# A change to a kernel

A Trainium2 kernel in raw Bass. Each change is traced through the code before it is run; then its result is given, and at the end why.

## The reference

~~~python
import numpy as np
import jax
import jax.numpy as jnp
def _softmax(x, axis=-1):
    return jax.nn.softmax(x, axis=axis)
def _gelu(x):
    return jax.nn.gelu(x, approximate=True)
def _silu(x):
    return jax.nn.silu(x)
def _sigmoid(x):
    return jax.nn.sigmoid(x)
def _layernorm(x, axis=-1, eps=1e-05):
    m = jnp.mean(x, axis=axis, keepdims=True)
    v = jnp.var(x, axis=axis, keepdims=True)
    return (x - m) / jnp.sqrt(v + eps)
def _scatter_add(tgt, idx, src, axis=0):
    return tgt.at[idx].add(src)
def _segment_sum(src, seg, n):
    return jax.ops.segment_sum(src, seg, n)
kernel_name = 'mk_cond_resid_d1_seqx_r2_4806c4'
def setup_inputs(seed: int=0):
    np.random.seed(seed)
    _w = jnp.asarray
    def _rec_inputs():
        import jax
        import jax.numpy as jnp
        _rk = jax.random.key(seed)
        x = 0.000341 + 1 * jax.random.normal(jax.random.fold_in(_rk, 1), (4, 1024, 512), jnp.float32)
        _lenS = 1024 - jax.random.randint(jax.random.fold_in(_rk, 7), (4,), 0, max(1, 1024 // 4) + 1, jnp.int32)
        _lenS2 = 1024 - jax.random.randint(jax.random.fold_in(_rk, 8), (4,), 0, max(1, 1024 // 4) + 1, jnp.int32)
        cond_512 = -0.003599 + 1.01223 * jax.random.normal(jax.random.fold_in(_rk, 11), (4, 256), jnp.float32)
        return (x, cond_512)
    x, cond_512 = _rec_inputs()
    def _L0_cond_setup():
        import jax, jax.numpy as jnp
        import numpy as np
        B, L, D = (8, 1024, 512)
        key = jax.random.key(seed)
        k0, k1, k2, k3 = jax.random.split(key, 4)
        hidden0 = jax.random.normal(k0, (B, D // 2), dtype=jnp.float32)
        hidden1 = jax.random.normal(k1, (B, D // 2), dtype=jnp.float32)
        x = jax.random.normal(k2, (B, L, D), dtype=jnp.float32)
        W = jax.random.normal(k3, (3 * D, D), dtype=jnp.float32) * (1.0 / np.sqrt(3 * D))
        b = jnp.zeros((D,), dtype=jnp.float32)
        return {'hidden0': hidden0, 'hidden1': hidden1, 'x': x, 'W': W, 'b': b}
    _L0_cond_all = _L0_cond_setup()
    _L0_cond_in = {k: v for k, v in _L0_cond_all.items() if k in ('W', 'b')}
    del _L0_cond_all
    return {'x': x, 'cond_512': cond_512, 'L0_cond_W': _L0_cond_in['W'], 'L0_cond_b': _L0_cond_in['b']}
def reference(x, cond_512, L0_cond_W, L0_cond_b):
    import jax
    import jax.numpy as jnp
    def _L0_cond_ref(hidden0, hidden1, x, W, b):
        import jax, jax.numpy as jnp
        import numpy as np
        B, L, D = (8, 1024, 512)
        hidden = jnp.concatenate([hidden0, hidden1], axis=-1)
        x_mean = jnp.mean(x, axis=1, keepdims=True)
        ones_L = jnp.ones((1, L, 1), dtype=x.dtype)
        fused = jnp.concatenate([x, x_mean * ones_L, hidden[:, None, :] * ones_L], axis=-1)
        relation = jax.nn.relu(jnp.einsum('bld,do->blo', fused, W) + b)
        return relation
    x = x + _L0_cond_ref(cond_512, cond_512, x, L0_cond_W, L0_cond_b)
    return x
_drawn_inputs = setup_inputs
def setup_inputs(seed=0):
    import zlib
    import numpy as np
    out = dict(_drawn_inputs(seed))
    spreads = {'L0_cond_b': (0.0, 0.1)}
    factors = {}
    for name, (base, spread) in spreads.items():
        noise = np.random.default_rng([zlib.crc32(name.encode()), seed]).standard_normal(out[name].shape)
        drawn = base * np.exp(spread * noise) if base else spread * noise
        out[name] = jnp.asarray(drawn.astype(out[name].dtype))
    for name, factor in factors.items():
        out[name] = (out[name] * factor).astype(out[name].dtype)
    return out
~~~

## The kernel

This version passes the check below.

~~~python
from contextlib import ExitStack
import concourse.bass as bass
from concourse import mybir
F32 = mybir.dt.float32
F32R = mybir.dt.float32r
BF16 = mybir.dt.bfloat16
ALU = mybir.AluOpType
ACT = mybir.ActivationFunctionType
P = 128
Q = 32
NQ = P // Q
ORDER = (0, 2, 1, 3)
LOW, HIGH = (0, 1), (2, 3)
NL = 512
HL = NL // 2
LB = NL // Q
XT_BANKS = 2
Y_BANKS = 4
SLOTS = 4
RELU_RING = 8
BACK_RING = 4
WARM = 14
def build(nc, x, cond, w, bvec, out):
    B, L, D = x.shape
    C = cond.shape[1]
    NK = D // P
    H = L // NL
    G = B * H
    CK = C // P
    LAST = G - 1
    assert D == NK * P and D == NQ * NK * Q and H == 2 and w.shape == (3 * D, D) and 2 * C == D
    assert B == 4 and NK % XT_BANKS == 0 and NK == Y_BANKS == BACK_RING and RELU_RING == H * NK
    pieces = [(0, l, HL, k) for l in (0, HL) for k in range(NK)]
    pieces += [(g, 0, NL, k) for g in range(1, G) for k in range(NK)]
    def pieces_to(g):
        return NK * g + NK * (g > 0 if isinstance(g, int) else 1)
    tiles = [(g, t) for g in range(LAST) for t in range(NK)]
    SAVED = H * NK
    def steps_of_x(n, ahead):
        return 1 if SLOTS <= n // NK + ahead < G else 0
    xv = x.rearrange("b (h lb lm) (j e) -> (b h) j lm lb e", h=H, lm=Q, j=NQ)
    ov = out.rearrange("b (h lb lm) (j e) -> (b h) j lm lb e", h=H, lm=Q, j=NQ)
    NR = NL // P
    x_rows = x.rearrange("b (h r p) o -> (b h) p r o", h=H, p=P)
    out_rows = out.rearrange("b (h r p) o -> (b h) p r o", h=H, p=P)
    wv = w[0:2 * D, :].rearrange("(s j k m) o -> s j m k o", s=2, j=NQ, m=Q)
    w3v = w[2 * D:3 * D, :].rearrange("(r p k) o -> r p k o", r=2, k=CK)
    cv = cond.rearrange("b (j e) -> j b e", j=NQ)
    bias_line = nc.dram_tensor("bias_line", [D], F32).ap()
    def by_tile(rows):
        return rows.rearrange("p (j t m) -> p t j m", j=NQ, t=NK)
    def as_tiles(rows):
        return rows.rearrange("p t (j m) -> p t j m", j=NQ)
    with ExitStack() as ctx:
        def sb(name, shape, dt=F32):
            return ctx.enter_context(nc.sbuf_tensor(name, shape, dt))
        def psum(name, shape):
            return ctx.enter_context(nc.psum_tensor(name, shape, F32))
        def sem(name):
            return ctx.enter_context(nc.semaphore(name))
        xa = sb("xa", [P, G, LB, P])
        w1 = sb("w1", [P, NK, D])
        w2 = sb("w2", [P, NK, D])
        w3 = sb("w3", [P, 2, CK, D])
        w3sum = sb("w3sum", [P, CK, D])
        w2x = sb("w2x", [P, D])
        ones = sb("ones", [P, Q])
        w1h = sb("w1h", [P, NK, NK, P], F32R)
        w1l = sb("w1l", [P, NK, NK, P], F32R)
        xh = sb("xh", [P, SLOTS, NK, NL], F32R)
        xl = sb("xl", [P, SLOTS, NK, NL], F32R)
        relu_t = sb("relu_t", [P, RELU_RING, NL])
        back = sb("back", [P, BACK_RING, LB, Q])
        cond_c = sb("cond_c", [P, Q, CK])
        cond_t = sb("cond_t", [P, CK, Q])
        b_row = sb("b_row", [P, P])
        xsum = sb("xsum", [P, G + 1, NK])
        bsum = sb("bsum", [P, NK])
        last_bias = sb("last_bias", [P, D])
        const_row = sb("const_row", [P, P])
        bias_row = sb("bias_row", [P, P])
        bias = sb("bias", [P, B, NK, Q])
        warm = sb("warm", [P, NL], BF16)
        act_warm = sb("act_warm", [P, 1])
        ps_xt = psum("ps_xt", [P, XT_BANKS, NL])
        ps_y = psum("ps_y", [P, Y_BANKS, NL])
        ps_const = psum("ps_const", [P, NL])
        ps_mean = psum("ps_mean", [P, NL])
        x0_landed = [sem(f"x0_landed{h}") for h in range(2)]
        x_landed = [sem(f"x_landed{g}") for g in range(G)]
        w1_landed = [sem(f"w1_landed{k}") for k in range(NK - 1)]
        w2_landed, w3_landed = sem("w2_landed"), sem("w3_landed")
        cond_landed, b_landed = sem("cond_landed"), sem("b_landed")
        stored = sem("stored")
        warm_zeroed, cond_zeroed, ones_set = sem("warm_zeroed"), sem("cond_zeroed"), sem("ones_set")
        w1h_ready, w1l_ready, w3_added = sem("w1h_ready"), sem("w1l_ready"), sem("w3_added")
        cond_spread, const_summed, const_ready = sem("cond_spread"), sem("const_summed"), sem("const_ready")
        halves_summed, bsum_ready = sem("halves_summed"), sem("bsum_ready")
        w2x_step = sem("w2x_step")
        mean_done, bias_summed, bias_ready = sem("mean_done"), sem("bias_summed"), sem("bias_ready")
        xt_ready, xh_ready, xl_ready = sem("xt_ready"), sem("xh_ready"), sem("xl_ready")
        y_ready, y_saved, relu_done = sem("y_ready"), sem("y_saved"), sem("relu_done")
        turned_back, added = sem("turned_back"), sem("added")
        last_x_landed = sem("last_x_landed")
        bias_stored, last_bias_landed = sem("bias_stored"), sem("last_bias_landed")
        last_biased, last_added = sem("last_biased"), sem("last_added")
        def load_x0(eng, half, quadrants):
            lbs = slice(half * LB // 2, (half + 1) * LB // 2)
            for j in quadrants:
                eng.dma_start(xa[Q * j:Q * j + Q, 0, lbs], xv[0, j, :, lbs]).then_inc(x0_landed[half], 16)
        def load_x(eng, g, quadrants):
            for j in quadrants:
                eng.dma_start(xa[Q * j:Q * j + Q, g], xv[g, j]).then_inc(x_landed[g], 16)
        def load_w1(eng, first, end, quadrants):
            for j in quadrants:
                eng.dma_start(w1[Q * j:Q * j + Q, first:end], wv[0, j, :, first:end]).then_inc(w1_landed[first], 16)
        def load_w2(eng, quadrants):
            for j in quadrants:
                eng.dma_start(w2[Q * j:Q * j + Q], wv[1, j]).then_inc(w2_landed, 16)
        last_x = w3[:].rearrange("p r k o -> p (r k) o")
        def store_last(eng, r, cols, added_steps):
            eng.wait_ge(last_added, added_steps)
            eng.dma_start(out_rows[LAST, :, r, cols], last_x[:, r, cols]).then_inc(stored, 16)
        block = ctx.enter_context(nc.Block())
        @block.sync
        def _(sp):
            load_x0(sp, 0, LOW)
            load_w1(sp, 0, 1, LOW)
            load_w1(sp, 1, 2, LOW)
            load_w1(sp, 2, NK, LOW)
            load_x0(sp, 1, LOW)
            sp.wait_ge(cond_zeroed, 1)
            for j in range(NQ):
                sp.dma_start(cond_c[Q * j:Q * j + B], cv[j].rearrange("b (m k) -> b m k", k=CK)).then_inc(cond_landed, 16)
            load_x(sp, 1, ORDER)
            load_x(sp, 2, ORDER)
            for r in range(2):
                sp.dma_start(w3[:, r], w3v[r]).then_inc(w3_landed, 16)
            load_w2(sp, ORDER)
            for j in range(NQ):
                sp.dma_start(b_row[Q * j:Q * j + Q], bvec[P * j:P * j + P].partition_broadcast(Q)).then_inc(b_landed, 16)
            for g in range(3, G):
                load_x(sp, g, ORDER)
            sp.wait_ge(w3_added, 1)
            for r in range(NR):
                sp.dma_start(last_x[:, r], x_rows[LAST, :, r]).then_inc(last_x_landed, 16)
            for g in range(LAST):
                if g == LAST - 1:
                    sp.wait_ge(bias_summed, B)
                    for j in range(NQ):
                        sp.dma_start(bias_line[P * j:P * j + P], bias_row[Q * j + B - 1]).then_inc(bias_stored, 16)
                    sp.wait_ge(bias_stored, 16 * NQ)
                    sp.dma_start(last_bias[:], bias_line.partition_broadcast(P)).then_inc(last_bias_landed, 16)
                sp.wait_ge(added, NK * (g + 1))
                for j in ORDER:
                    sp.dma_start(ov[g, j], xa[Q * j:Q * j + Q, g]).then_inc(stored, 16)
            for r in range(NR - 1):
                store_last(sp, r, slice(0, D), r + 1)
            store_last(sp, NR - 1, slice(D // 2, D), NR + 1)
            sp.wait_ge(stored, 16 * (NQ * LAST + NR + 1))
        @block.gpsimd
        def _(pool):
            nc.gpsimd.memset(cond_c[:], 0.0).then_inc(cond_zeroed, 1)
            for k in range(NK):
                pool.wait_ge(w1_landed[min(k, NK - 2)], 16 * NQ)
                pool.wait_ge(w1h_ready, k + 1)
                nc.gpsimd.tensor_tensor(as_tiles(w1l[:, k]), by_tile(w1[:, k]), as_tiles(w1h[:, k]),
                                        ALU.subtract).then_inc(w1l_ready, 1)
            def residual(g, t, n):
                pool.wait_ge(turned_back, n)
                rows = xa[:, g, :, Q * t:Q * t + Q]
                nc.gpsimd.tensor_tensor(rows, rows, back[:, t], ALU.add).then_inc(added, 1)
            pool.wait_ge(w3_landed, 16 * 2)
            nc.gpsimd.tensor_tensor(w3sum[:], w3[:, 0], w3[:, 1], ALU.add).then_inc(w3_added, 1)
            with pool.Fori(0, LAST) as g:
                for t in range(NK):
                    residual(g, t, NK * g + t + 1)
        @block.scalar
        def _(act):
            load_x0(act, 0, HIGH)
            act.wait_ge(ones_set, 1)
            nc.scalar.activation(act_warm[:], ones[:, 0:1], ACT.Relu)
            load_w1(act, 0, 1, HIGH)
            load_w1(act, 1, 2, HIGH)
            load_w1(act, 2, NK, HIGH)
            load_x0(act, 1, HIGH)
            def w1_high(k):
                act.wait_ge(w1_landed[min(k, NK - 2)], 16 * NQ)
                nc.scalar.activation(as_tiles(w1h[:, k]), by_tile(w1[:, k]), ACT.Copy).then_inc(w1h_ready, 1)
            def x_high(n):
                g, l, nl, k = pieces[n]
                part = g + 1 if g else l // HL
                act.wait_ge(xt_ready, n + 1)
                nc.scalar.activation(xh[:, g % SLOTS, k, l:l + nl], ps_xt[:, n % XT_BANKS, 0:nl], ACT.Copy,
                                     accum_out=xsum[:, part, k:k + 1]).then_inc(xh_ready, 1)
            def save(n):
                act.wait_ge(y_ready, n + 1)
                nc.scalar.activation(relu_t[:, n % RELU_RING], ps_y[:, n % Y_BANKS], ACT.Copy).then_inc(y_saved, 1)
            def relu(n):
                g, t = tiles[n]
                products, slot = ps_y[:, t], n % RELU_RING
                if n < SAVED:
                    act.wait_ge(y_saved, n + 1)
                    products = relu_t[:, slot]
                else:
                    act.wait_ge(y_ready, n + 1)
                    act.wait_ge(turned_back, n + 1 - RELU_RING)
                if n % (H * NK) == 0:
                    act.wait_ge(bias_ready, g // H + 1)
                nc.scalar.activation(relu_t[:, slot], products, ACT.Relu,
                                     bias=bias[:, g // H, t, g // H:g // H + 1]).then_inc(relu_done, 1)
            x_high(0)
            x_high(1)
            w1_high(0)
            w1_high(1)
            for k in range(2, NK):
                x_high(k)
                w1_high(k)
            for n in range(NK, pieces_to(H) - 2):
                x_high(n)
            save(0)
            x_high(pieces_to(H) - 2)
            x_high(pieces_to(H) - 1)
            for n in range(1, NK):
                save(n)
            n_x = pieces_to(H)
            x_high(n_x)
            x_high(n_x + 1)
            save(NK)
            x_high(n_x + 2)
            x_high(n_x + 3)
            for n in range(NK + 1, SAVED):
                save(n)
            n_x += NK
            assert n_x + NK == pieces_to(SLOTS)
            for n in range(len(tiles)):
                relu(n)
                for _n in range(1 if n < NK else steps_of_x(n, 2)):
                    x_high(n_x)
                    n_x += 1
            store_last(act, NR - 1, slice(0, D // 2), NR)
        @block.vector
        def _(dve):
            def turn_x(n):
                g, l, nl, k = pieces[n]
                if k == 0:
                    if g == 0:
                        dve.wait_ge(x0_landed[l // HL], 16 * NQ)
                    else:
                        dve.wait_ge(x_landed[g], 16 * NQ)
                if n >= XT_BANKS:
                    dve.wait_ge(xl_ready, n + 1 - XT_BANKS)
                nc.vector.transpose(ps_xt[:, n % XT_BANKS, 0:nl],
                                    xa[:, g, l // Q:(l + nl) // Q, Q * k:Q * k + Q]).then_inc(xt_ready, 1)
            def x_low(n):
                g, l, nl, k = pieces[n]
                dve.wait_ge(xh_ready, n + 1)
                nc.vector.tensor_tensor(xl[:, g % SLOTS, k, l:l + nl], ps_xt[:, n % XT_BANKS, 0:nl],
                                        xh[:, g % SLOTS, k, l:l + nl], ALU.subtract).then_inc(xl_ready, 1)
            def turn_back(n):
                dve.wait_ge(relu_done, n + 1)
                if n >= BACK_RING:
                    dve.wait_ge(added, n + 1 - BACK_RING)
                nc.vector.transpose(back[:, n % BACK_RING], relu_t[:, n % RELU_RING].rearrange("p (lb om) -> p lb om", om=Q)
                                    ).then_inc(turned_back, 1)
            def mean_terms(b):
                if b == 0:
                    nc.vector.tensor_tensor(xsum[:, 1], xsum[:, 0], xsum[:, 1], ALU.add).then_inc(halves_summed, 1)
                    dve.wait_ge(w2_landed, 16 * NQ)
                    dve.wait_ge(halves_summed, 1)
                else:
                    dve.wait_ge(mean_done, b)
                    dve.wait_ge(w2x_step, NK * b)
                nc.vector.tensor_tensor(bsum[:], xsum[:, H * b + 1], xsum[:, H * b + 2], ALU.add).then_inc(bsum_ready, 1)
                dve.wait_ge(bsum_ready, b + 1)
                nc.vector.tensor_scalar(w2x[:], w2[:, 0], bsum[:, 0:1], None, ALU.mult).then_inc(w2x_step, 1)
                for k in range(1, NK):
                    dve.wait_ge(w2x_step, NK * b + k)
                    nc.vector.scalar_tensor_tensor(out=w2x[:], in0=w2[:, k], scalar=bsum[:, k:k + 1], in1=w2x[:],
                                                   op0=ALU.mult, op1=ALU.add).then_inc(w2x_step, 1)
            def last_rows(step, r, y, cols):
                biased = relu_t[:, NK + r, cols]
                dve.wait_ge(y_ready, NK * LAST + step)
                nc.vector.tensor_tensor(biased, y, last_bias[:, cols], ALU.add).then_inc(last_biased, 1)
                dve.wait_ge(last_biased, step)
                nc.vector.scalar_tensor_tensor(out=last_x[:, r, cols], in0=biased, scalar=0.0, in1=last_x[:, r, cols],
                                               op0=ALU.max, op1=ALU.add).then_inc(last_added, 1)
            def sum_bias(b):
                dve.wait_ge(mean_done, b + 1)
                nc.vector.scalar_tensor_tensor(out=bias_row[:], in0=ps_mean[:, 0:P], scalar=1.0 / L, in1=const_row[:],
                                               op0=ALU.mult, op1=ALU.add).then_inc(bias_summed, 1)
                dve.wait_ge(bias_summed, b + 1)
                nc.vector.transpose(bias[:, b], bias_row[:].rearrange("p (t b) -> p t b", b=Q)).then_inc(bias_ready, 1)
            def turn_and_split(first, end):
                for n in range(first, end):
                    early = n + 1 < end and pieces[n + 1][3] > 0
                    if early:
                        turn_x(n + 1)
                    x_low(n)
                    if n + 1 < end and not early:
                        turn_x(n + 1)
            nc.vector.memset(warm[:], 0.0).then_inc(warm_zeroed, 1)
            nc.vector.memset(ones[:], 1.0).then_inc(ones_set, 1)
            turn_x(0)
            turn_and_split(0, pieces_to(1))
            dve.wait_ge(cond_landed, 16 * NQ)
            nc.vector.transpose(cond_t[:], cond_c[:].rearrange("p m k -> p k m")).then_inc(cond_spread, 1)
            turn_x(pieces_to(1))
            turn_and_split(pieces_to(1), pieces_to(H))
            turn_x(pieces_to(H))
            turn_and_split(pieces_to(H), pieces_to(H + 1))
            mean_terms(0)
            dve.wait_ge(const_summed, 1)
            dve.wait_ge(b_landed, 16 * NQ)
            nc.vector.tensor_tensor(const_row[:], ps_const[:, 0:P], b_row[:], ALU.add).then_inc(const_ready, 1)
            dve.wait_ge(const_ready, 1)
            sum_bias(0)
            turn_x(pieces_to(H + 1))
            turn_and_split(pieces_to(H + 1), pieces_to(SLOTS))
            mean_terms(1)
            n_x = pieces_to(SLOTS)
            for n in range(len(tiles)):
                if n == 1:
                    sum_bias(1)
                elif n == NK * (H + 1):
                    sum_bias(2)
                elif n == NK * H * (B - 1):
                    sum_bias(B - 1)
                turn_back(n)
                for _n in range(steps_of_x(n, 3)):
                    if n % NK == 0:
                        turn_x(n_x)
                    if n % NK < NK - 1:
                        turn_x(n_x + 1)
                    x_low(n_x)
                    n_x += 1
                if n // NK + SLOTS - 1 < G and n // NK > 0 and n // NK % H == 0 and n % NK == NK - 1:
                    mean_terms(n // NK // H + 1)
            dve.wait_ge(last_bias_landed, 16)
            dve.wait_ge(last_x_landed, 16 * NR)
            for r in range(NR - 1):
                last_rows(r + 1, r, ps_y[:, r].rearrange("p (t j m) -> p j t m", t=NK, j=NQ), slice(0, D))
            for half in range(2):
                last_rows(NR + half, NR - 1, ps_y[:, (NR - 1) * (1 - half), 0:D // 2], slice(half * D // 2, (half + 1) * D // 2))
        @block.tensor
        def _(pe):
            pe.wait_ge(warm_zeroed, 1)
            for _n in range(WARM):
                nc.tensor.matmul(ps_mean[:], warm[:, 0:P], warm[:], start=True, stop=True)
            def mm(t, ls, lhs, rhs, start=False, stop=False):
                return nc.tensor.matmul(ps_y[:, t, ls], lhs, rhs, start=start, stop=stop, skip_group_check=True)
            def product(slot, k, t, ls=slice(0, NL)):
                mm(t, ls, w1h[:, k, t], xh[:, slot, k, ls], start=(k == 0))
                mm(t, ls, w1h[:, k, t], xl[:, slot, k, ls])
                return mm(t, ls, w1l[:, k, t], xh[:, slot, k, ls], stop=(k == NK - 1))
            def tile(g, slot, t):
                for k in range(NK):
                    if t == 0:
                        pe.wait_ge(xl_ready, pieces_to(g) + k + 1)
                    last = product(slot, k, t)
                last.then_inc(y_ready, 1)
            def mean_bias(b):
                pe.wait_ge(w2x_step, NK * b + NK)
                for j in range(NQ):
                    last = nc.tensor.matmul(ps_mean[Q * j:Q * j + Q, 0:P], ones[:, 0:Q], w2x[:, P * j:P * j + P], start=True, stop=True)
                last.then_inc(mean_done, 1)
            def group0_low(half, k):
                ls = slice(half * HL, (half + 1) * HL)
                if half == 0:
                    pe.wait_ge(w1l_ready, k + 1)
                for t in range(NK):
                    mm(t, ls, w1l[:, k, t], xh[:, 0, k, ls])
            for half in range(2):
                ls = slice(half * HL, (half + 1) * HL)
                for k in range(NK):
                    pe.wait_ge(xh_ready, NK * half + k + 1)
                    if half == 0:
                        pe.wait_ge(w1h_ready, k + 1)
                    if half == 1 and k == NK - 1:
                        pe.wait_ge(xl_ready, NK * H)
                        for t in range(NK):
                            mm(t, ls, w1h[:, k, t], xh[:, 0, k, ls])
                            mm(t, ls, w1h[:, k, t], xl[:, 0, k, ls])
                            mm(t, ls, w1l[:, k, t], xh[:, 0, k, ls], stop=True).then_inc(y_ready, 1)
                        break
                    for t in range(NK):
                        mm(t, ls, w1h[:, k, t], xh[:, 0, k, ls], start=(half == 0 and k == 0))
                    pe.wait_ge(xl_ready, NK * half + k + 1)
                    for t in range(NK):
                        mm(t, ls, w1h[:, k, t], xl[:, 0, k, ls])
                    if half == 0 and k > 0:
                        group0_low(half, k - 1)
                    elif half == 1:
                        group0_low(half, k)
                if half == 0:
                    group0_low(half, NK - 1)
            for t in range(NK):
                pe.wait_ge(y_saved, t + 1)
                tile(1, 1, t)
            pe.wait_ge(cond_spread, 1)
            pe.wait_ge(w3_added, 1)
            for j in range(NQ):
                for k in range(CK):
                    last = nc.tensor.matmul(ps_const[Q * j:Q * j + Q, 0:P], cond_t[:, k], w3sum[:, k, P * j:P * j + P],
                                            start=(k == 0), stop=(k == CK - 1))
            last.then_inc(const_summed, 1)
            mean_bias(0)
            for t in range(NK):
                pe.wait_ge(y_saved, NK + t + 1)
                for k in range(NK):
                    if t == 0:
                        pe.wait_ge(xl_ready, pieces_to(H) + k + 1)
                    if t == NK - 1 and k == NK // 2:
                        pe.wait_ge(bias_ready, 1)
                        mean_bias(1)
                    last = product(H % SLOTS, k, t)
                last.then_inc(y_ready, 1)
            with pe.Fori(1, B - 1) as b:
                for t in range(NK):
                    pe.wait_ge(relu_done, NK * H * b + t + 1)
                    tile(H * b + 1, (H * b + 1) % SLOTS, t)
                for t in range(NK):
                    pe.wait_ge(relu_done, NK * (H * b + 1) + t + 1)
                    tile(H * b + H, (H * b + H) % SLOTS, t)
                    if t == 2:
                        pe.wait_ge(bias_ready, b + 1)
                        mean_bias(b + 1)
            def last_product(y, k, r, cols_h, cols_l, start, stop):
                rows = slice(P * r, P * r + P)
                slot = LAST % SLOTS
                nc.tensor.matmul(y, xh[:, slot, k, rows], cols_h, start=start, stop=False, skip_group_check=True)
                nc.tensor.matmul(y, xh[:, slot, k, rows], cols_l, start=False, stop=False, skip_group_check=True)
                return nc.tensor.matmul(y, xl[:, slot, k, rows], cols_h, start=False, stop=stop, skip_group_check=True)
            for r in range(NR - 1):
                pe.wait_ge(relu_done, NK * (LAST - 1) + r + 1)
                for k in range(NK):
                    if r == 0:
                        pe.wait_ge(xl_ready, pieces_to(LAST) + k + 1)
                    last = last_product(ps_y[:, r], k, r, w1h[:, k], w1l[:, k], k == 0, k == NK - 1)
                last.then_inc(y_ready, 1)
            for half in range(2):
                if half == 0:
                    pe.wait_ge(relu_done, NK * LAST)
                else:
                    pe.wait_ge(last_biased, 1)
                y = ps_y[:, (NR - 1) * (1 - half), 0:D // 2]
                for k in range(NK):
                    js = slice(half * NQ // 2, (half + 1) * NQ // 2)
                    cols_h = w1h[:, k].rearrange("p t (j m) -> p j t m", j=NQ)[:, js]
                    cols_l = w1l[:, k].rearrange("p t (j m) -> p j t m", j=NQ)[:, js]
                    last = last_product(y, k, NR - 1, cols_h, cols_l, k == 0, k == NK - 1)
                last.then_inc(y_ready, 1)
_INS = ['x', 'cond_512', 'L0_cond_W', 'L0_cond_b']
_OUTS = [((4, 1024, 512), 'float32')]
def kernel(**inputs):
    import numpy as _np
    import concourse.bacc as _bacc
    from concourse import mybir as _mybir
    from concourse.bass_utils import run_bass_kernel_spmd as _run
    nc = _bacc.Bacc("TRN2", target_bir_lowering=False, num_devices=1)
    arrays, args = {}, []
    for name in _INS:
        a = _np.ascontiguousarray(inputs[name])
        arrays[f"in_{name}_dram"] = a
        args.append(nc.dram_tensor(f"in_{name}_dram", a.shape, _mybir.dt.from_np(a.dtype), kind="ExternalInput").ap())
    for i, (shape, dtype) in enumerate(_OUTS):
        dt = _mybir.dt.from_np(_np.dtype(dtype))
        args.append(nc.dram_tensor(f"out_{i}_dram", shape, dt, kind="ExternalOutput").ap())
    build(nc, *args)
    r = _run(nc, [arrays], core_ids=[0])
    return r.results[0]["out_0_dram"]
~~~

## The check

Each version is built for the chip and then run in the instruction-level simulator with its race detector on. The run must end, and the outputs must be finite and agree with the reference within bounds. A version can fail by a data race, a semaphore race, a deadlock, NaN or inf, wrong values, a read of memory that it has not written, or a refusal by the build. The simulator fills memory that was never written with NaN and refuses most reads of bytes that still belong to an earlier tile. The race detector takes semaphore waits and drains, with what follows from them, as order. Queue order serves between TensorE's matmuls and transposes, except in the row-tile case below; on another engine it does not order a compute instruction's write after an earlier compute instruction's read, whatever the distance. It also counts as data races, when nothing orders them, two engines on one PSUM bank and 32-partition quadrant, reads included; two matmuls from different row tiles of one tiling mode into one bank and quadrant; and two Pool instructions in which different Q7 cores both read or both write the same 16 partitions, the cores being counted from each operand's start partition. A wait on an engine's compute instruction covers its earlier compute instructions. Most reads of SBUF or PSUM bytes last written under another tensor's name are refused, padding included.

## Change 1, to the kernel above

~~~diff
--- before.py
+++ after.py
@@ -77,6 +77,9 @@
         xsum = sb("xsum", [P, G + 1, NK])
         bsum = sb("bsum", [P, NK])
         last_bias = sb("last_bias", [P, D])
+        two_rows = sb("two_rows", [P, P])
+        two_rows_r = sb("two_rows_r", [P, P], F32R)
+        last_hl = sb("last_hl", [P, D // 2], F32R)
         const_row = sb("const_row", [P, P])
         bias_row = sb("bias_row", [P, P])
         bias = sb("bias", [P, B, NK, Q])
@@ -104,6 +107,8 @@
         last_x_landed = sem("last_x_landed")
         bias_stored, last_bias_landed = sem("bias_stored"), sem("last_bias_landed")
         last_biased, last_added = sem("last_biased"), sem("last_added")
+        rows_zeroed, rows_set, rows_ready = sem("rows_zeroed"), sem("rows_set"), sem("rows_ready")
+        last_hi_ready, last_hl_ready = sem("last_hi_ready"), sem("last_hl_ready")
         def load_x0(eng, half, quadrants):
             lbs = slice(half * LB // 2, (half + 1) * LB // 2)
             for j in quadrants:
@@ -145,7 +150,7 @@
             for r in range(NR):
                 sp.dma_start(last_x[:, r], x_rows[LAST, :, r]).then_inc(last_x_landed, 16)
             for g in range(LAST):
-                if g == LAST - 1:
+                if g == LAST - 2:
                     sp.wait_ge(bias_summed, B)
                     for j in range(NQ):
                         sp.dma_start(bias_line[P * j:P * j + P], bias_row[Q * j + B - 1]).then_inc(bias_stored, 16)
@@ -161,6 +166,10 @@
         @block.gpsimd
         def _(pool):
             nc.gpsimd.memset(cond_c[:], 0.0).then_inc(cond_zeroed, 1)
+            nc.gpsimd.memset(two_rows[:], 0.0).then_inc(rows_zeroed, 1)
+            pool.wait_ge(rows_zeroed, 1)
+            for p in (0, P // 2):
+                nc.gpsimd.memset(two_rows[p:p + 1], 1.0).then_inc(rows_set, 1)
             for k in range(NK):
                 pool.wait_ge(w1_landed[min(k, NK - 2)], 16 * NQ)
                 pool.wait_ge(w1h_ready, k + 1)
@@ -238,6 +247,10 @@
                 for _n in range(1 if n < NK else steps_of_x(n, 2)):
                     x_high(n_x)
                     n_x += 1
+            act.wait_ge(rows_set, 2)
+            nc.scalar.activation(two_rows_r[:], two_rows[:], ACT.Copy).then_inc(rows_ready, 1)
+            act.wait_ge(last_bias_landed, 16)
+            nc.scalar.activation(last_hl[:], last_bias[:, D // 2:D], ACT.Copy).then_inc(last_hi_ready, 1)
             store_last(act, NR - 1, slice(0, D // 2), NR)
         @block.vector
         def _(dve):
@@ -340,8 +353,14 @@
             dve.wait_ge(last_x_landed, 16 * NR)
             for r in range(NR - 1):
                 last_rows(r + 1, r, ps_y[:, r].rearrange("p (t j m) -> p j t m", t=NK, j=NQ), slice(0, D))
-            for half in range(2):
-                last_rows(NR + half, NR - 1, ps_y[:, (NR - 1) * (1 - half), 0:D // 2], slice(half * D // 2, (half + 1) * D // 2))
+            low = slice(P // 2, P)
+            dve.wait_ge(last_hi_ready, 1)
+            nc.vector.tensor_tensor(last_hl[low], last_bias[low, D // 2:D], last_hl[low], ALU.subtract).then_inc(last_hl_ready, 1)
+            last_rows(NR, NR - 1, ps_y[:, NR - 1, 0:D // 2], slice(0, D // 2))
+            dve.wait_ge(y_ready, NK * LAST + NR + 1)
+            rest = last_x[:, NR - 1, D // 2:D]
+            nc.vector.scalar_tensor_tensor(out=rest, in0=ps_y[:, 0, 0:D // 2], scalar=0.0, in1=rest,
+                                           op0=ALU.max, op1=ALU.add).then_inc(last_added, 1)
         @block.tensor
         def _(pe):
             pe.wait_ge(warm_zeroed, 1)
@@ -444,11 +463,15 @@
                 else:
                     pe.wait_ge(last_biased, 1)
                 y = ps_y[:, (NR - 1) * (1 - half), 0:D // 2]
+                if half == 1:
+                    pe.wait_ge(rows_ready, 1)
+                    pe.wait_ge(last_hl_ready, 1)
+                    nc.tensor.matmul(y, two_rows_r[:], last_hl[:], start=True, stop=False, skip_group_check=True)
                 for k in range(NK):
                     js = slice(half * NQ // 2, (half + 1) * NQ // 2)
                     cols_h = w1h[:, k].rearrange("p t (j m) -> p j t m", j=NQ)[:, js]
                     cols_l = w1l[:, k].rearrange("p t (j m) -> p j t m", j=NQ)[:, js]
-                    last = last_product(y, k, NR - 1, cols_h, cols_l, k == 0, k == NK - 1)
+                    last = last_product(y, k, NR - 1, cols_h, cols_l, k == 0 and half == 0, k == NK - 1)
                 last.then_inc(y_ready, 1)
 _INS = ['x', 'cond_512', 'L0_cond_W', 'L0_cond_b']
 _OUTS = [((4, 1024, 512), 'float32')]
~~~

### Trace

1. Hunks in order, with NK=4, G=8, LAST=7, B=4, NR=4.
- New SBUF tensors `two_rows` [128,128] F32, `two_rows_r` [128,128] F32R, `last_hl` [128,256] F32R.
- New semaphores `rows_zeroed`, `rows_set`, `rows_ready`, `last_hi_ready`, `last_hl_ready`.
- SP: the bias round trip (`bias_row` to `bias_line` to `last_bias`) moves from g==6 to g==5.
- Pool: memset of `two_rows` to 0, a wait, then memsets of partitions 0 and 64 to 1.
- ACT: copies into `two_rows_r` and `last_hl` before `store_last`.
- DVE: subtract on `last_hl[64:128]`; the last half reads `ps_y[:, 0, 0:256]` with no bias add.
- PE: a seed matmul with `start=True` into bank 0 for half 1; the products of that half lose `start`.

2. Space. The additions are 512+512+1024 = 2048 bytes per partition. Existing bytes: xa 65536, w1 8192, w2 8192, w3 8192, w3sum 4096, w2x 2048, ones 128, w1h 8192, w1l 8192, xh 32768, xl 32768, relu_t 16384, back 8192. That makes 202880. Small ones: cond_c 256, cond_t 256, b_row 512, xsum 144, bsum 16, last_bias 2048, const_row 512, bias_row 512, bias 2048, warm 1024, act_warm 4, together 7332. Old total 210212, new total 212260. The Trainium skill, "SBUF — State Buffer", gives 224 KiB active less a 16 KiB descriptor scratch, about 208 KiB. The margin is about 550 bytes before alignment padding. Nearly all sizes are multiples of 128; only xsum, bsum and act_warm could pad, by under 250 bytes together at 128-byte alignment. It fits, narrowly. Semaphores number about 50 of the 256 on the core, of which some are reserved.

3. The moved SP block: can it deadlock? At g==5, SP has waited `added >= 20` and issued stores 0..4, then waits `bias_summed >= 4`. `sum_bias(3)` runs on DVE at n == NK*H*(B-1) = 24, before `turn_back(24)`. DVE reaching n=24 needs `relu_done >= 24`, `added >= 20` (turn_back(23) waits 24-4) and `mean_done >= 4`. All x loads on SP were issued earlier. No engine except SP waits on `stored`. The delayed store of g=5 is needed by nobody: `xa[:, 5]` is not reused. After the block SP waits `added >= 24` and `added >= 28` as before. No cycle forms through SP.

4. Does `bias_row` stay valid? Increments of `bias_summed`: sum_bias(0), (1) at n=1, (2) at n=12, (3) at n=24; the value 4 comes only from the last. No later write to `bias_row` exists, and the transpose that follows only reads. The DMA read is ordered by `sp.wait_ge(bias_summed, B)`. `last_bias` has the DMA as sole writer; readers wait `last_bias_landed >= 16`, now on both DVE and ACT, and one DMA alone raises it.

5. Pool memsets. The zero fill of all 128 partitions is followed by `pool.wait_ge(rows_zeroed, 1)`, so both row writes come after it. The two row memsets have no wait between them. The check counts two Pool instructions in which different cores both write the same 16 partitions. The first writes partition 0 (block 0-15), the second partition 64 (block 64-79). Counted from each start partition both use core 0, and the blocks differ, so there is neither overlap nor a second core on one block. The neighbours need the same test: `memset(cond_c)` and `memset(two_rows)` both start at partition 0 over 128 partitions, so each block has the same core in both. The following subtract for `w1l[:, 0]` writes all partitions from 0: block 64-79 is written by core 4 there and by relative core 0 in the memset at p=64, in different tensors. Is that pair ordered? The subtract waits `w1_landed` and `w1h_ready`, neither of which follows `rows_set`. If the rule goes by partitions whatever the bytes, this is a race; if it needs shared bytes, it is none. The check lists this case apart from ordinary overlap ("both read or both write the same 16 partitions"), and its including read-read pairs fits a rule about partitions. Memset 2 and the subtract are adjacent Pool instructions. The Trainium skill, "GPSIMD Engine Reference", says consecutive Pool instructions are no barrier between cores, though its measured hazard concerns data another core wrote. In the passing code every Pool operand starts at partition 0, so it never exercises this case. The suspicion stays open: block 64-79 is written by core 0 and then core 4 with no wait.

6. `rows_set >= 2` needs both increments, so ACT's read of `two_rows` is ordered after both. Start partitions 0 and 64 are quadrant starts. `two_rows_r` is fully written by ACT, and PE waits `rows_ready >= 1`.

7. `last_hl`. ACT writes all 128 partitions; DVE waits `last_hi_ready` and rewrites 64..127 in place, both inputs starting at partition 64, one quadrant. PE waits `last_hl_ready`, which follows the ACT write through DVE. Both writers output F32R, matching the matmul operand.

8. Deadlock among ACT, DVE and PE? ACT's new waits come after relu(27); `last_bias_landed` depends only on step 3. DVE waits `last_hi_ready` after rows 0..2, which need `y_ready` 29..31 from PE, needing only `relu_done`. PE half 1 waits `last_biased >= 1` and `last_hl_ready`, both produced before DVE waits `y_ready >= 32` and 33. Each wait has its producer upstream.

9. Bank 0 reuse. The seed matmul overwrites `ps_y[:, 0, 0:256]`; DVE's read of row 0 is covered by `pe.wait_ge(last_biased, 1)`. DVE reads bank 3 at `y_ready >= 32` while PE writes bank 0, different banks. The final read waits `y_ready >= 28+4+1 = 33`, raised by the last matmul of half 1.

10. Values. The seed gives out[m,n] = last_hl[0,n] + last_hl[64,n] = hi + (bias - hi) for all m, since rows 0 and 64 of `two_rows_r` are ones. The Trainium skill, "PSUM — Partial Sum Buffer", says the first matmul clears the bank's bits and sets those it writes, so the twelve later matmuls add. Their columns run j=2,3, t, m, which is 256..511 in natural order, matching `last_bias[:, 256:512]`. `last_added` counts 1..3, 4, 5; ACT waits 4, SP waits 5, as the stores need.

11. Weighing. Values, semaphore counts, PSUM use and liveness close. Space fits by about 550 bytes. The one open item is step 5: `memset(two_rows[64:65])` counted as core 0 on partitions 64-79, next to full-width Pool writes by core 4. The earlier zero fill is ordered by `rows_zeroed`, which leaves the `w1l` subtract, in another tensor. No byte is shared between them, and the measured hazard concerns shared data. The forecast is a pass, the riskiest access on shared bytes being that row memset over the zero fill, closed by `pool.wait_ge(rows_zeroed, 1)`; a data race report from the partition rule is the main alternative.

Verdict before the run: it passes the check (chance of passing: 62 in 100).

### Result

The version failed with a data race.

~~~text
RaceCondition: Serialization hazard (Pool instruction with Q7 core 0 writing SBUF partitions 64-79 then Pool instruction with Q7 core 4 writing SBUF partitions 64-79): the earlier instruction is Pool instruction #8 and engine Pool is only synchronized with Pool instructions through #6 when the current instruction issues; two Q7 cores both reading, or both writing, the same 16 SBUF partitions at the same time can corrupt data and hang the Pool engine (seen on trn2 hardware). Make the Pool engine wait for the earlier instruction's completion before it issues the current one.
Earlier instruction:
I-167 :  PL Memset out=[dt.float32@two_rows_set+8192:[[128, 1], [1, 128]]] mode=Const constant=1065353216  update:S[rows_set]++1
Current instruction:
I-170 :  PL TensorTensor wait:S[w1h_ready]>=1 out=[dt.float32r@w1l_set:[[2048, 128], [1, 512]]] in=[dt.float32@w1_set:[[2048, 128], [32, 4], [128, 4], [1, 32]], dt.float32r@w1h_set:[[2048, 128], [1, 512]]] op=AluOpType.subtract  update:S[w1l_ready]++1
~~~

## Trying a fix

Step 5 found this fault. Pool instruction #8 is `memset(two_rows[64:65])`, core 0 on partitions 64-79; the first `w1l` subtract, I-170, uses core 4 there, synchronized only through #6. Pool must wait for `rows_set` at 2 before that subtract.

~~~diff
--- before.py
+++ after.py
@@ -171,4 +171,5 @@
             for p in (0, P // 2):
                 nc.gpsimd.memset(two_rows[p:p + 1], 1.0).then_inc(rows_set, 1)
+            pool.wait_ge(rows_set, 2)
             for k in range(NK):
                 pool.wait_ge(w1_landed[min(k, NK - 2)], 16 * NQ)
~~~

The wait covers both row memsets before any `w1l` subtract issues, and every later Pool operand starts at partition 0. The two memsets raise `rows_set` to exactly 2 and depend on nothing later, so no deadlock follows, and no space is added. Steps 3, 9 and 10 hold for order, bank 0 and values. The remaining risk is a fault in the new tail that the early stop hid, in the seed matmul or the in-place `last_hl`. Chance of passing: 90 in 100.

The patched version passed the check.

The run confirms the wait as a cure: the subtract now issues after both row memsets have completed, and no second fault showed; the patched version was not run on a chip. The change is kept whole. What is given up is the overlap of those memsets with the first `w1_landed` and `w1h_ready` waits and that subtract. The same wait directly before that subtract would give the same order.

## Why change 1 failed

The deciding rule comes from the check's text and the message: two unordered Pool instructions race when different Q7 cores both write the same 16 partitions, cores counted from each operand's start partition. Shared bytes are not required. Before the change every Pool operand started at partition 0, so each block kept one core.

The message reports corruption and hangs seen on trn2; this kernel was not run on a chip.

The trace in hindsight. Step 5 named the exact pair: "block 64-79 is written by core 0 and then core 4 with no wait". Step 11 then set it aside, as no more than the main alternative to a pass: "No byte is shared between them, and the measured hazard concerns shared data." That assumed the rule needs overlapping bytes, and it put the skill's measured hazard in place of the check's own wording, which says nothing of bytes and includes read-read pairs, as step 5 had noted. With no `pool.wait_ge(rows_set, ...)` in the Pool block of the failing version, nothing orders the pair, so the forecast should have been a failure by a data race. The patched version adds that wait and passes.

Step 2 has one false count. Padding at 128-byte alignment is 112 + 112 + 124 = 348 bytes, not "under 250", which is still inside the margin of about 550 bytes. Step 8 is false where it says that rows 0..2 need "only `relu_done`": at `r == 0` PE also waits on `xl_ready`, which DVE raises earlier in its tile loop, so the liveness conclusion stands. The trace named no second fault, and the run of the patched version showed none.

To carry over. When a change leaves Pool instructions whose operands start at different partitions with no wait between them, count the Q7 cores from each operand's start partition. Where different cores both read or both write one block of 16 partitions, the earlier instruction's completion has to be ordered, by a wait on it or on a later Pool compute instruction or by an explicit drain, before the later one issues, even when the tensors differ.
